# A change to a kernel

A Trainium2 kernel in Tile for eight cores. Each change is traced through the code before it is run; then its result is given, and at the end why.

## The inputs

From the reference program:

~~~python
kernel_name = 'mk_seq_postln_d1_jaxref_r4_8d1ddb'
~~~

The reference program's inputs, by name, type and shape, before any split over the cores:

~~~text
L0_attn_x: bfloat16 [4, 1024, 512]
L0_attn_Wq: bfloat16 [512, 1024]
L0_attn_Wk: bfloat16 [512, 256]
L0_attn_Wv: bfloat16 [512, 256]
L0_attn_Wo: bfloat16 [1024, 512]
L0_attn_lambda_q1: bfloat16 [32]
L0_attn_lambda_k1: bfloat16 [32]
L0_attn_lambda_q2: bfloat16 [32]
L0_attn_lambda_k2: bfloat16 [32]
L0_attn_gn_w: bfloat16 [1024]
L0_attn_gn_b: bfloat16 [1024]
L0_ffn_W_up: bfloat16 [2048, 512]
L0_ffn_W_gate: bfloat16 [2048, 512]
L0_ffn_W_down: bfloat16 [512, 2048]
~~~

## The kernel

This version passes the check below. Lines that stand in the diff are not repeated here, as marked.

~~~python
# ... lines 1 to 16 stand in the diff
    return {
        "L0_attn_Wq": (None, j),
        "L0_attn_Wk": (None, j),
        "L0_attn_Wv": (None, j),
        "L0_attn_gn_w": (j,),
        "L0_attn_gn_b": (j,),
        "L0_ffn_W_up": (r, None),
        "L0_ffn_W_gate": (r, None),
        "L0_ffn_W_down": (None, r),
    }
def _tables():
# ... lines 28 to 41 stand in the diff
    out = outs[0]
    cossin_np, rotid_np, blk_np = _tables()
    cs_d = nc.inline_tensor(cossin_np, name="cs_tab")
    ri_d = nc.inline_tensor(rotid_np, name="ri_tab")
    bo_d = nc.inline_tensor(blk_np, name="bo_tab")
    with (
        tc.tile_pool(name="const", bufs=1) as cp,
        tc.tile_pool(name="big", bufs=5) as bp,
# ... lines 50 to 166 stand in the diff
            nc.vector.tensor_scalar(out=sc[:], in0=pw[:, 0:3], scalar1=1e-8, scalar2=None, op0=ALU.add)
            th = cp.tile([128, 2, 3], F32, name="wth")
            nc.vector.tensor_scalar(out=th[:, 0, :], in0=sc[:], scalar1=0.5, scalar2=None, op0=ALU.mult)
            nc.vector.tensor_scalar(out=th[:, 1, :], in0=sc[:], scalar1=-0.5, scalar2=None, op0=ALU.mult)
# ... lines 171 to 253 stand in the diff
            pg = psM.tile([128, 512], F32, tag="m", name=f"pg{b}")
            nc.tensor.matmul(pg[:, 0:4], lhsT=bones[:], rhs=mv[:].rearrange("p a b -> p (a b)"), start=True, stop=True)
            gs = cp.tile([128, 2, 2], F32, name=f"gs{b}")
            nc.vector.tensor_copy(out=gs[:].rearrange("p a b -> p (a b)"), in_=pg[:, 0:4])
            gv = cp.tile([128, 2], F32, name=f"gv{b}")
            nc.vector.tensor_tensor(out=gv[:], in0=gs[:, :, 0], in1=gs[:, :, 0], op=ALU.mult)
            nc.vector.tensor_tensor(out=gv[:], in0=gs[:, :, 1], in1=gv[:], op=ALU.subtract)
            nc.vector.tensor_scalar(out=gv[:], in0=gv[:], scalar1=1e-5, scalar2=None, op0=ALU.add)
            nc.gpsimd.tensor_tensor(out=gv[:], in0=gv[:], in1=neghalf[:], op=ALU.pow)
            ga = cp.tile([128, 2], F32, name=f"ga{b}")
            nc.vector.tensor_tensor(out=ga[:], in0=gv[:], in1=gn08[:, 0, :], op=ALU.mult)
# ... lines 265 to 271 stand in the diff
                    in0=OT[:, blk, :].rearrange("p (r t) -> p r t", r=8),
# ... lines 273 to 283 stand in the diff
            mv = wp.tile([128, 2], F32, tag="lnmv", name=f"lnmv{nm}")
            nc.vector.bn_aggr(out=mv[:], in_=st[:])
            rs = wp.tile([128, 1], F32, tag="lnrs", name=f"lnrs{nm}")
# ... lines 287 to 339 stand in the diff
~~~

## The check

Each version is built for the chip and then run in the instruction-level simulator with its race detector on. The run must end, and the outputs must be finite and agree with the reference within bounds. A version can fail by a data race, a semaphore race, a deadlock, NaN or inf, wrong values, a read of memory that it has not written, or a refusal by the build. The simulator fills memory that was never written with NaN and refuses most reads of bytes that still belong to an earlier tile. Tile gives a tile its slot at its first write; tiles of one tag take their slots in the order in which the code first writes them, while other ready work may be reordered; a deadlock over slots is found when the kernel is built.

## Change 1, to the kernel above

~~~diff
--- before.py
+++ after.py
@@ -1,16 +1,21 @@
 import math
+import ml_dtypes
 import numpy as np
 import concourse.bass as bass
 import concourse.tile as tile
 from concourse import mybir
 BF = mybir.dt.bfloat16
 F32 = mybir.dt.float32
+I32 = mybir.dt.int32
 ACT = mybir.ActivationFunctionType
 ALU = mybir.AluOpType
 AX = mybir.AxisListType
+ENG = mybir.EngineType
 GROUP = [list(range(8))]
 T = 1024
 SCALE = 1.0 / math.sqrt(32.0)
+RL_LO = 1e-30
+RL_HI = 1e20
 def input_shard_spec():
     j = ("core_b", "hbm")
     r = ("core_a", "core_b", "hbm")
@@ -28,14 +33,15 @@
     d = np.arange(128) % 32
     inv = 1.0 / 10000.0 ** ((d // 2) * 2 / 32.0)
     ang = inv[:, None] * np.arange(T)[None, :]
-    cossin = np.concatenate([np.cos(ang), np.sin(ang)], axis=1).astype(np.float32)
+    cossin = np.concatenate([np.cos(ang), np.sin(ang)], axis=1)
     rot = np.zeros((128, 128), np.float32)
     for p in range(0, 128, 2):
         rot[p + 1, p] = -1.0
         rot[p, p + 1] = 1.0
     ident = np.eye(128, dtype=np.float32)
     blk = np.kron(np.eye(2), np.ones((64, 64))).astype(np.float32) / 64.0
-    return cossin, np.concatenate([rot, ident], axis=1), blk
+    bf = ml_dtypes.bfloat16
+    return cossin.astype(bf), np.concatenate([rot, ident], axis=1).astype(bf), blk
 def kernel(tc, ins, outs):
     nc = tc.nc
     x = ins["L0_attn_x"]
@@ -50,117 +56,154 @@
         tc.tile_pool(name="work", bufs=2) as wp,
         tc.tile_pool(name="psS", bufs=3, space=bass.MemoryType.PSUM) as psS,
         tc.tile_pool(name="psM", bufs=2, space=bass.MemoryType.PSUM) as psM,
+        tc.manual_schedule(engines={ENG.PE, ENG.Activation, ENG.Pool}),
     ):
         pid = nc.sync.partition_id()
-        xt = []
-        for b in range(2):
-            xb = bp.tile([128, 8, 512], BF, tag="big", name=f"x{b}")
-            xt.append(xb)
+        rotid = cp.tile([128, 256], BF, name="rotid")
+        nc.scalar.dma_start(out=rotid[:], in_=ri_d[:, :])
+        rot = rotid[:, 0:128]
+        ident = rotid[:, 128:256]
+        xt = [bp.tile([128, 8, 512], BF, tag="big", name="x0"), None]
         def load_x(b):
             src = x[bass.ds((pid // 4) * 2 + b, 1), :, :].rearrange("o (n p) d -> p (o n) d", p=128)
             for h in range(4):
                 nc.sync.dma_start(out=xt[b][:, 2 * h : 2 * h + 2, :], in_=src[:, 2 * h : 2 * h + 2, :])
-        load_x(0)
-        rotid = cp.tile([128, 256], BF, name="rotid")
-        nc.gpsimd.dma_start(out=rotid[:], in_=ri_d[:, :])
-        rot = rotid[:, 0:128]
-        ident = rotid[:, 128:256]
+        wk1 = cp.tile([128, 4, 64], BF, name="wk1")
+        nc.scalar.dma_start(out=wk1[:], in_=ins["L0_attn_Wk"][:, :].rearrange("(k p) f -> p k f", p=128))
         wq = cp.tile([128, 4, 256], BF, name="wq")
         nc.scalar.dma_start(out=wq[:], in_=ins["L0_attn_Wq"][:, :].rearrange("(k p) f -> p k f", p=128))
-        wk = cp.tile([128, 4, 2, 64], BF, name="wk")
-        for c in range(2):
-            nc.scalar.dma_start(out=wk[:, :, c, :], in_=ins["L0_attn_Wk"][:, :].rearrange("(k p) f -> p k f", p=128))
+        load_x(0)
+        cs = cp.tile([128, 2, T], BF, name="cs")
+        for h in range(2):
+            nc.sync.dma_start(out=cs[:, :, h * 512 : (h + 1) * 512], in_=cs_d[:, :].rearrange("p (c t) -> p c t", c=2)[:, :, h * 512 : (h + 1) * 512])
         wv = cp.tile([128, 4, 64], BF, name="wv")
-        nc.scalar.dma_start(out=wv[:], in_=ins["L0_attn_Wv"][:, :].rearrange("(k p) f -> p k f", p=128))
-        cs = cp.tile([128, 2 * T], BF, name="cs")
-        nc.gpsimd.dma_start(out=cs[:], in_=cs_d[:, :])
-        bones = cp.tile([128, 128], F32, name="bones")
-        nc.sync.dma_start(out=bones[:], in_=bo_d[:, :])
+        nc.sync.dma_start(out=wv[:], in_=ins["L0_attn_Wv"][:, :].rearrange("(k p) f -> p k f", p=128))
         wnat = bp.tile([128, 4, 1024], BF, tag="big", name="wnat")
         wu_n = wnat[:, 0, :].rearrange("p (n d) -> p n d", n=2)
         wg_n = wnat[:, 1, :].rearrange("p (n d) -> p n d", n=2)
         wd_n = wnat[:, 2, :].rearrange("p (n d) -> p n d", n=4)
-        nc.scalar.dma_start(out=wu_n, in_=ins["L0_ffn_W_up"][:, :].rearrange("(n p) d -> p n d", p=128))
-        nc.scalar.dma_start(out=wg_n, in_=ins["L0_ffn_W_gate"][:, :].rearrange("(n p) d -> p n d", p=128))
-        nc.scalar.dma_start(out=wd_n, in_=ins["L0_ffn_W_down"][:, :].rearrange("(n p) e -> p n e", p=128))
+        nc.sync.dma_start(out=wu_n, in_=ins["L0_ffn_W_up"][:, :].rearrange("(n p) d -> p n d", p=128))
+        nc.sync.dma_start(out=wg_n, in_=ins["L0_ffn_W_gate"][:, :].rearrange("(n p) d -> p n d", p=128))
+        nc.sync.dma_start(out=wd_n, in_=ins["L0_ffn_W_down"][:, :].rearrange("(n p) e -> p n e", p=128))
         lam4 = cp.tile([128, 4, 32], BF, name="lam4")
         for n, k in enumerate(("q1", "k1", "q2", "k2")):
             nc.sync.dma_start(out=lam4[:, n, :], in_=ins["L0_attn_lambda_" + k][None, :].to_broadcast([128, 32]))
+        xt[1] = bp.tile([128, 8, 512], BF, tag="big", name="x1")
+        load_x(1)
         gnwb = cp.tile([128, 2, 2], BF, name="gnwb")
         nc.sync.dma_start(out=gnwb[:, 0, :], in_=ins["L0_attn_gn_w"][:].rearrange("(b p) -> p b", p=128))
         nc.sync.dma_start(out=gnwb[:, 1, :], in_=ins["L0_attn_gn_b"][:].rearrange("(b p) -> p b", p=128))
-        load_x(1)
+        bones = cp.tile([128, 128], F32, name="bones")
+        nc.sync.dma_start(out=bones[:], in_=bo_d[:, :])
         wo = cp.tile([128, 8, 512], BF, name="wo")
-        nc.scalar.dma_start(out=wo[:], in_=ins["L0_attn_Wo"][:, :].rearrange("(k p) d -> p k d", p=128))
+        nc.sync.dma_start(out=wo[:], in_=ins["L0_attn_Wo"][:, :].rearrange("(k p) d -> p k d", p=128))
         xres = cp.tile([128, 4, 512], BF, name="xres")
         nc.sync.dma_start(out=xres[:], in_=x[:, bass.ds(pid * 128, 128), :].rearrange("b p d -> p b d"))
+        warm = cp.tile([128, 512], BF, name="warm")
+        nc.vector.memset(warm[:], 0.0)
         neghalf = cp.tile([128, 2], F32, name="neghalf")
         nc.gpsimd.memset(neghalf[:], -0.5)
-        lprod = cp.tile([128, 2, 32], F32, name="lprod")
-        nc.vector.tensor_tensor(out=lprod[:], in0=lam4[:, 0:4:2, :], in1=lam4[:, 1:4:2, :], op=ALU.mult)
-        lsum = cp.tile([128, 2], F32, name="lsum")
-        nc.vector.tensor_reduce(out=lsum[:], in_=lprod[:], axis=AX.X, op=ALU.add)
-        lexp = cp.tile([128, 2], F32, name="lexp")
-        nc.scalar.activation(out=lexp[:], in_=lsum[:], func=ACT.Exp)
-        nlam = cp.tile([128, 1], F32, name="nlam")
-        nc.vector.tensor_tensor(out=nlam[:], in0=lexp[:, 1:2], in1=lexp[:, 0:1], op=ALU.subtract)
-        nc.vector.tensor_scalar(out=nlam[:], in0=nlam[:], scalar1=-0.2, scalar2=None, op0=ALU.add)
-        gn08 = cp.tile([128, 2, 2], F32, name="gn08")
-        nc.vector.tensor_scalar(out=gn08[:], in0=gnwb[:], scalar1=0.8, scalar2=None, op0=ALU.mult)
-        qk = {}
-        vaug = {}
-        def project(b, evac_act):
+        onesf = cp.tile([128, 128], F32, name="onesf")
+        nc.gpsimd.memset(onesf[:], 1.0 / (2048 * 512))
+        one1 = cp.tile([128, 1], F32, name="one1")
+        nc.gpsimd.memset(one1[:], 1.0)
+        vaug = []
+        for b in range(2):
+            va = cp.tile([128, 8, 65], BF, name=f"va{b}")
+            nc.gpsimd.memset(va[:, :, 64:65], 1.0)
+            vaug.append(va)
+        wk = cp.tile([128, 4, 2, 64], BF, name="wk")
+        for c in range(2):
+            nc.vector.tensor_copy(out=wk[:, :, c, :], in_=wk1[:])
+        pwarm = psS.tile([128, 2, 512], F32, tag="S", name="pwarm")
+        for n in range(10):
+            nc.tensor.matmul(pwarm[:, n % 2, :], lhsT=warm[:, 0:128], rhs=warm[:], start=True, stop=True)
+        qk = [cp.tile([128, 3, T], BF, name=f"qr{b}") for b in range(2)]
+        def project_units(b, dense):
             xT = bp.tile([128, 4, T], BF, tag="big", name=f"xT{b}")
-            for n in range(8):
+            qr, va = qk[b], vaug[b]
+            state = {}
+            def xpose(n):
                 pt = psM.tile([128, 4, 128], BF, tag="m", name=f"pt{b}_{n}")
                 for k in range(4):
                     nc.tensor.transpose(pt[:, k, :], xt[b][:, n, k * 128 : (k + 1) * 128], ident)
-                if evac_act and n % 2:
+                if dense and n % 2:
                     nc.scalar.copy(out=xT[:, :, n * 128 : (n + 1) * 128], in_=pt[:])
                 else:
                     nc.vector.tensor_copy(out=xT[:, :, n * 128 : (n + 1) * 128], in_=pt[:])
-            va = cp.tile([128, 8, 65], BF, name=f"va{b}")
-            nc.gpsimd.memset(va[:, :, 64:65], 1.0)
-            qr = cp.tile([128, 3, T], BF, name=f"qr{b}")
-            for h in range(2):
-                ts = slice(h * 512, (h + 1) * 512)
-                for blk in (2, 0, 1):
+            def proj(h, blk):
+                if dense:
                     pp = psS.tile([128, 2, 512], F32, tag="S", name=f"pp{b}{h}{blk}")
+                    dst, rdst = pp[:, 0, :], pp[:, 1, :]
+                else:
+                    pp = psM.tile([128, 512], F32, tag="m", name=f"pp{b}{h}{blk}")
+                    dst, rdst = pp[:], None
+                for k in range(4):
+                    w = wk[:, k, :, :] if blk == 2 else wq[:, k, blk * 128 : (blk + 1) * 128]
+                    nc.tensor.matmul(dst, lhsT=w, rhs=xT[:, k, h * 512 : (h + 1) * 512], start=(k == 0), stop=(k == 3))
+                qs = wp.tile([128, 512], BF, tag="qs", bufs=3, name=f"qs{b}{h}{blk}")
+                if dense:
+                    nc.scalar.copy(out=qs[:], in_=dst)
+                else:
+                    nc.vector.tensor_copy(out=qs[:], in_=dst)
+                t1 = wp.tile([128, 512], BF, tag="t1", name=f"t1{b}{h}{blk}")
+                eng = nc.vector if dense else nc.gpsimd
+                eng.tensor_tensor(out=t1[:], in0=qs[:], in1=cs[:, 0, h * 512 : h * 512 + 512], op=ALU.mult)
+                state[h, blk] = (qs, t1, rdst)
+            def rope(h, blk):
+                qs, t1, pr = state.pop((h, blk))
+                if pr is None:
+                    prt = psM.tile([128, 512], F32, tag="m", name=f"pr{b}{h}{blk}")
+                    pr = prt[:]
+                nc.tensor.matmul(pr, lhsT=rot, rhs=qs[:], start=True, stop=True)
+                t2 = wp.tile([128, 512], BF, tag="t2", name=f"t2{b}{h}{blk}")
+                nc.vector.tensor_tensor(out=t2[:], in0=pr, in1=cs[:, 1, h * 512 : h * 512 + 512], op=ALU.mult)
+                nc.vector.tensor_tensor(out=qr[:, blk, h * 512 : (h + 1) * 512], in0=t1[:], in1=t2[:], op=ALU.add)
+            def vproj(half):
+                if half == 0:
+                    state["pv"] = psM.tile([128, 8, 64], F32, tag="m", name=f"pv{b}")
+                pv = state["pv"]
+                for n in range(4 * half, 4 * half + 4):
                     for k in range(4):
-                        w = wk[:, k, :, :] if blk == 2 else wq[:, k, blk * 128 : (blk + 1) * 128]
-                        nc.tensor.matmul(pp[:, 0, :], lhsT=w, rhs=xT[:, k, ts], start=(k == 0), stop=(k == 3))
-                    qs = wp.tile([128, 512], BF, tag="qs", name=f"qs{b}{h}{blk}")
-                    if evac_act:
-                        nc.scalar.copy(out=qs[:], in_=pp[:, 0, :])
-                    else:
-                        nc.vector.tensor_copy(out=qs[:], in_=pp[:, 0, :])
-                    nc.tensor.matmul(pp[:, 1, :], lhsT=rot, rhs=qs[:], start=True, stop=True)
-                    t1 = wp.tile([128, 512], BF, tag="t1", name=f"t1{b}{h}{blk}")
-                    nc.vector.tensor_tensor(out=t1[:], in0=qs[:], in1=cs[:, h * 512 : h * 512 + 512], op=ALU.mult)
-                    t2 = wp.tile([128, 512], BF, tag="t2", name=f"t2{b}{h}{blk}")
-                    nc.vector.tensor_tensor(out=t2[:], in0=pp[:, 1, :], in1=cs[:, T + h * 512 : T + h * 512 + 512], op=ALU.mult)
-                    nc.vector.tensor_tensor(out=qr[:, blk, ts], in0=t1[:], in1=t2[:], op=ALU.add)
-                if h == 0:
-                    pv = psM.tile([128, 8, 64], F32, tag="m", name=f"pv{b}")
-                    for n in range(8):
-                        for k in range(4):
-                            nc.tensor.matmul(pv[:, n, :], lhsT=xT[:, k, n * 128 : (n + 1) * 128], rhs=wv[:, k, :], start=(k == 0), stop=(k == 3), skip_group_check=True)
+                        nc.tensor.matmul(pv[:, n, :], lhsT=xT[:, k, n * 128 : (n + 1) * 128], rhs=wv[:, k, :], start=(n == 0 and k == 0), stop=(k == 3), skip_group_check=True)
+                if half == 1:
                     nc.vector.tensor_copy(out=va[:, :, 0:64], in_=pv[:])
-            qk[b] = qr
-            vaug[b] = va
-        def ternary():
+            def vboth():
+                vproj(0)
+                vproj(1)
+            order = [lambda n=n: xpose(n) for n in range(4)]
+            seq = [(h, blk) for h in range(2) for blk in (2, 0, 1)]
+            for n, (h, blk) in enumerate(seq):
+                if n == 1:
+                    order += [lambda n=n: xpose(n) for n in range(4, 8)] if not dense else []
+                order.append(lambda h=h, blk=blk: proj(h, blk))
+                if n >= 1:
+                    order.append(lambda p=seq[n - 1]: rope(*p))
+                if dense and n < 4:
+                    order.append(lambda n=n: xpose(4 + n))
+                if n == 3:
+                    order.append(vboth)
+            order.append(lambda p=seq[-1]: rope(*p))
+            if dense:
+                xp = [f for f in order]
+            return order
+        W = {}
+        def ternary_abs():
             part = cp.tile([128, 3], F32, name="wpart")
             for n in range(3):
                 nc.scalar.activation(out=wnat[:, 3, :], in_=wnat[:, n, :], func=ACT.Abs, accum_out=part[:, n : n + 1])
+            W["part"] = part
+        def ternary_gather():
             allp = cp.tile([128, 8, 3], F32, name="allp")
             with tc.collective(replica_groups=GROUP, shared_outs=[allp[:]], sems=1) as cc:
                 (s0,) = cc.sems
-                inc = cc.remote_dma_broadcast_einops(allp[:], part[:], remote_sem=s0, repeat="R p f -> S p R f")
-                cc.wait_inc(s0, inc, acquire=[allp[:]])
+                inc = cc.remote_dma_broadcast_einops(allp[:], W["part"][:], remote_sem=s0, repeat="R p f -> S p R f")
+                W["pend"] = lambda: cc.wait_inc(s0, inc, acquire=[allp[:]])
+                W["pend"]()
+            W["allp"] = allp
+        def ternary_scale():
             tot = cp.tile([128, 3], F32, name="wtot")
-            nc.vector.tensor_reduce(out=tot[:], in_=allp[:].rearrange("p r f -> p f r"), axis=AX.X, op=ALU.add)
-            onesf = cp.tile([128, 128], F32, name="onesf")
-            nc.gpsimd.memset(onesf[:], 1.0 / (2048 * 512))
+            nc.vector.tensor_reduce(out=tot[:], in_=W["allp"][:].rearrange("p r f -> p f r"), axis=AX.X, op=ALU.add)
             pw = psM.tile([128, 512], F32, tag="m", name="pw")
             nc.tensor.matmul(pw[:, 0:3], lhsT=onesf[:], rhs=tot[:], start=True, stop=True)
             sc = cp.tile([128, 3], F32, name="wsc")
@@ -171,83 +214,154 @@
             ssum = cp.tile([128, 1], F32, name="ssum")
             nc.vector.tensor_tensor(out=ssum[:], in0=sc[:, 1:2], in1=sc[:, 2:3], op=ALU.mult)
             nc.vector.tensor_tensor(out=ssum[:], in0=ssum[:], in1=th[:, 0, 0:1], op=ALU.mult)
-            wsend = bp.tile([128, 3072], BF, tag="big", name="wsend")
-            for n in range(3):
-                w = wnat[:, n, :]
-                a = wp.tile([128, 1024], BF, tag="wa", bufs=1, name=f"wa{n}")
-                c = wp.tile([128, 1024], BF, tag="wc", bufs=1, name=f"wc{n}")
-                tq = wp.tile([128, 1024], BF, tag="wt", bufs=1, name=f"wt{n}")
-                nc.vector.tensor_scalar(out=a[:], in0=w, scalar1=th[:, 0, n : n + 1], scalar2=None, op0=ALU.is_gt)
-                nc.vector.tensor_scalar(out=c[:], in0=w, scalar1=th[:, 1, n : n + 1], scalar2=None, op0=ALU.is_lt)
-                nc.vector.tensor_tensor(out=tq[:], in0=a[:], in1=c[:], op=ALU.subtract)
-                na, nb = (2, 4) if n < 2 else (4, 2)
-                ws = wsend[:, n * 1024 : (n + 1) * 1024].rearrange("p (k a c) -> p k a c", k=nb, a=na)
-                for i in range(na):
-                    pt = psM.tile([128, 4, 128], BF, tag="m", name=f"wtp{n}{i}")
-                    for k in range(nb):
-                        nc.tensor.transpose(pt[:, k, :], tq[:, i * nb * 128 + k * 128 : i * nb * 128 + (k + 1) * 128], ident)
-                    nc.vector.tensor_copy(out=ws[:, :, i, :], in_=pt[:, 0:nb, :])
+            W["th"], W["ssum"] = th, ssum
+            W["wsend"] = bp.tile([128, 3072], BF, tag="big", name="wsend")
+        def ternary_quant(n):
+            w, c, th = wnat[:, n, :], wnat[:, 3, :], W["th"]
+            nc.vector.tensor_scalar(out=c, in0=w, scalar1=th[:, 1, n : n + 1], scalar2=None, op0=ALU.is_lt)
+            nc.vector.scalar_tensor_tensor(out=w, in0=w, scalar=th[:, 0, n : n + 1], in1=c, op0=ALU.is_gt, op1=ALU.subtract)
+        def ternary_pose(n, half):
+            tq = wnat[:, n, :]
+            na, nb = (2, 4) if n < 2 else (4, 2)
+            ws = W["wsend"][:, n * 1024 : (n + 1) * 1024].rearrange("p (k a c) -> p a k c", k=nb, a=na)
+            ni = na // 2
+            pt = psM.tile([128, ni, nb, 128], BF, tag="m", name=f"wtp{n}{half}")
+            for i in range(ni):
+                for k in range(nb):
+                    s = ((half * ni + i) * nb + k) * 128
+                    nc.tensor.transpose(pt[:, i, k, :], tq[:, s : s + 128], ident)
+            nc.vector.tensor_copy(out=ws[:, half * ni : (half + 1) * ni, :, :], in_=pt[:])
+        def ternary_send():
             wall = cp.tile([128, 8, 3072], BF, name="wall")
             with tc.collective(replica_groups=GROUP, shared_outs=[wall[:]], sems=1) as cc:
                 (s0,) = cc.sems
-                inc = cc.remote_dma_broadcast_einops(wall[:], wsend[:], remote_sem=s0, repeat="R p f -> S p R f")
+                inc = cc.remote_dma_broadcast_einops(wall[:], W["wsend"][:], remote_sem=s0, repeat="R p f -> S p R f")
                 cc.wait_inc(s0, inc, acquire=[wall[:]])
-            return wall, th, ssum
-        def attention(b):
+            W["wall"] = wall
+        OTs = [bp.tile([128, 2, T], BF, tag="OT", bufs=2, name=f"OT{b}") for b in range(2)]
+        bst = [cp.tile([128, 2, 2, 6], F32, name=f"bst{b}") for b in range(2)]
+        rls = [cp.tile([128, 16, 4], F32, name=f"rl{b}") for b in range(2)]
+        Os = {}
+        steps = []
+        for b in range(2):
+            for i in range(8):
+                for blk in range(2):
+                    for j0 in range(0, i + 1, 4):
+                        steps.append((b, i, blk, j0, min(4, i + 1 - j0)))
+        NS = len(steps)
+        Stile, etile, accs = {}, {}, {}
+        def scores(u):
+            b, i, blk, j0, n = steps[u]
+            qr = qk[b]
+            S = [psS.tile([128, 2, 512], F32, tag="S", name=f"S{u}_{p}") for p in range(2)]
+            for jj in range(n):
+                j = j0 + jj
+                for rg in range(4):
+                    ps = slice(rg * 32, rg * 32 + 32)
+                    nc.tensor.matmul(
+                        S[rg // 2][:, rg % 2, jj * 128 : (jj + 1) * 128],
+                        lhsT=qr[ps, 2, j * 128 : (j + 1) * 128],
+                        rhs=qr[ps, blk, i * 128 : (i + 1) * 128],
+                        start=True, stop=True, skip_group_check=True,
+                    )
+            Stile[u] = S
+        def exps(u, p):
+            b, i, blk, j0, n = steps[u]
+            e = wp.tile([128, 2, 512], BF, tag="e", bufs=6, name=f"e{u}_{p}")
+            nc.scalar.activation(out=e[:, :, 0 : n * 128], in_=Stile[u][p][:, :, 0 : n * 128], func=ACT.Exp, scale=SCALE)
+            if j0 + n == i + 1:
+                dg = e[:, :, (n - 1) * 128 : n * 128]
+                nc.gpsimd.affine_select(out=dg, in_=dg, pattern=[[0, 2], [1, 128]], compare_op=ALU.is_ge, fill=0.0, base=0, channel_multiplier=-1)
+            etile[u, p] = e
+        def av(u, p):
+            b, i, blk, j0, n = steps[u]
+            if j0 == 0 and p == 0:
+                accs[b, i, blk] = psM.tile([128, 4, 65], F32, tag="m", name=f"acc{b}{i}{blk}")
+            acc = accs[b, i, blk]
+            e = etile.pop((u, p))
+            for jj in range(n):
+                for m in range(2):
+                    nc.tensor.matmul(
+                        acc[:, 2 * p + m, :],
+                        lhsT=e[:, m, jj * 128 : (jj + 1) * 128],
+                        rhs=vaug[b][:, j0 + jj, :],
+                        start=(j0 == 0 and jj == 0 and p == 0 and m == 0),
+                        stop=(j0 + jj == i),
+                        skip_group_check=True,
+                    )
+            if p == 1 and j0 + n == i + 1:
+                finish_block(b, i, blk, acc, "")
+        def finish_block(b, i, blk, acc, sfx):
+            if blk == 0:
+                Os[b, i] = wp.tile([128, 2, 128], BF, tag="O" + sfx, bufs=1 if sfx else 3, name=f"O{b}{i}{sfx}")
+            O = Os[b, i]
+            rl = rls[b][:, 2 * i + blk, :]
+            nc.vector.reciprocal(out=rl, in_=acc[:, :, 64])
+            nrm = wp.tile([128, 2, 2, 64], F32, tag="nrm" + sfx, bufs=1 if sfx else 2, name=f"nrm{b}{i}{blk}{sfx}")
+            nc.vector.tensor_tensor(out=nrm[:].rearrange("p a m f -> p (a m) f"), in0=acc[:, :, 0:64], in1=rl[:, :, None].to_broadcast([128, 4, 64]), op=ALU.mult)
+            nc.vector.scalar_tensor_tensor(
+                out=O[:, blk, :].rearrange("p (a f) -> p a f", a=2),
+                in0=nrm[:, :, 1, :], scalar=nlam[:, 0:1], in1=nrm[:, :, 0, :], op0=ALU.mult, op1=ALU.add,
+            )
+        def transpose_O(b, i, sfx=""):
+            O, OT = Os.pop((b, i)), OTs[b]
+            po = psM.tile([128, 2, 128], BF, tag="m", name=f"po{b}{i}{sfx}")
+            for blk in range(2):
+                nc.tensor.transpose(po[:, blk, :], O[:, blk, :], ident)
+            nc.vector.tensor_copy(out=OT[:, :, i * 128 : (i + 1) * 128], in_=po[:])
+            if i % 4 == 3:
+                for blk in range(2):
+                    nc.vector.bn_stats(out=bst[b][:, blk, i // 4, :], in_=OT[:, blk, (i - 3) * 128 : (i + 1) * 128])
+        def guard(b):
+            ext = cp.tile([128, 2], F32, name=f"ext{b}")
+            flat = rls[b][:].rearrange("p a m -> p (a m)")
+            nc.vector.tensor_reduce(out=ext[:, 0:1], in_=flat, axis=AX.X, op=ALU.min)
+            nc.vector.tensor_reduce(out=ext[:, 1:2], in_=flat, axis=AX.X, op=ALU.max)
+            nc.vector.tensor_scalar(out=ext[:, 0:1], in0=ext[:, 0:1], scalar1=RL_LO, scalar2=None, op0=ALU.is_lt)
+            bad = cp.tile([128, 1], F32, name=f"bad{b}")
+            nc.vector.scalar_tensor_tensor(out=bad[:], in0=ext[:, 1:2], scalar=RL_HI, in1=ext[:, 0:1], op0=ALU.is_gt, op1=ALU.add)
+            pb = psM.tile([1, 1], F32, tag="m", name=f"pb{b}")
+            nc.tensor.matmul(pb[:], lhsT=bad[:], rhs=one1[:], start=True, stop=True)
+            flag = cp.tile([1, 1], I32, name=f"flag{b}")
+            nc.vector.tensor_copy(out=flag[:], in_=pb[:])
+            rv = nc.values_load(flag[0:1, 0:1], min_val=0, max_val=128)
+            with tc.If(rv > 0):
+                exact_attention(b)
+        def exact_attention(b):
             qr, va = qk[b], vaug[b]
-            OT = bp.tile([128, 2, T], BF, tag="OT", bufs=1, name=f"OT{b}")
-            bst = cp.tile([128, 2, 2, 6], F32, name=f"bst{b}")
+            sx = bp.tile([128, 1024], F32, tag="big", name=f"xs{b}")
+            xe = bp.tile([128, 2, 1024], BF, tag="big", name=f"xe{b}")
+            mx = wp.tile([128, 1], F32, tag="xm", bufs=1, name=f"xm{b}")
             for i in range(8):
-                O = wp.tile([128, 2, 128], BF, tag="O", name=f"O{b}{i}")
+                L = (i + 1) * 128
                 for blk in range(2):
-                    acc = psM.tile([128, 4, 65], F32, tag="m", name=f"acc{b}{i}{blk}")
-                    for j0 in range(0, i + 1, 4):
-                        n = min(4, i + 1 - j0)
-                        S = [psS.tile([128, 2, 512], F32, tag="S", name=f"S{b}{i}{blk}{j0}{p}") for p in range(2)]
-                        for jj in range(n):
-                            j = j0 + jj
-                            for rg in range(4):
-                                ps = slice(rg * 32, rg * 32 + 32)
-                                nc.tensor.matmul(
-                                    S[rg // 2][:, rg % 2, jj * 128 : (jj + 1) * 128],
-                                    lhsT=qr[ps, 2, j * 128 : (j + 1) * 128],
-                                    rhs=qr[ps, blk, i * 128 : (i + 1) * 128],
-                                    start=True, stop=True, skip_group_check=True,
-                                )
-                        for p in range(2):
-                            e = wp.tile([128, 2, 512], BF, tag="e", bufs=6, name=f"e{b}{i}{blk}{j0}{p}")
-                            nc.scalar.activation(out=e[:, :, 0 : n * 128], in_=S[p][:, :, 0 : n * 128], func=ACT.Exp, scale=SCALE)
-                            if j0 + n == i + 1:
-                                dg = e[:, :, (n - 1) * 128 : n * 128]
-                                nc.gpsimd.affine_select(out=dg, in_=dg, pattern=[[0, 2], [1, 128]], compare_op=ALU.is_ge, fill=0.0, base=0, channel_multiplier=-1)
-                            for jj in range(n):
-                                for m in range(2):
-                                    nc.tensor.matmul(
-                                        acc[:, 2 * p + m, :],
-                                        lhsT=e[:, m, jj * 128 : (jj + 1) * 128],
-                                        rhs=va[:, j0 + jj, :],
-                                        start=(j0 == 0 and jj == 0 and p == 0 and m == 0),
-                                        stop=(j0 + jj == i),
-                                        skip_group_check=True,
-                                    )
-                    rl = wp.tile([128, 4, 1], F32, tag="rl", name=f"rl{b}{i}{blk}")
-                    nc.vector.reciprocal(out=rl[:], in_=acc[:, :, 64:65])
-                    nrm = wp.tile([128, 2, 2, 64], F32, tag="nrm", name=f"nrm{b}{i}{blk}")
-                    nc.vector.tensor_tensor(out=nrm[:].rearrange("p a m f -> p (a m) f"), in0=acc[:, :, 0:64], in1=rl[:].to_broadcast([128, 4, 64]), op=ALU.mult)
-                    nc.vector.scalar_tensor_tensor(
-                        out=O[:, blk, :].rearrange("p (a f) -> p a f", a=2),
-                        in0=nrm[:, :, 1, :], scalar=nlam[:, 0:1], in1=nrm[:, :, 0, :], op0=ALU.mult, op1=ALU.add,
-                    )
-                po = psM.tile([128, 2, 128], BF, tag="m", name=f"po{b}{i}")
-                for blk in range(2):
-                    nc.tensor.transpose(po[:, blk, :], O[:, blk, :], ident)
-                nc.vector.tensor_copy(out=OT[:, :, i * 128 : (i + 1) * 128], in_=po[:])
-                if i % 4 == 3:
-                    for blk in range(2):
-                        nc.vector.bn_stats(out=bst[:, blk, i // 4, :], in_=OT[:, blk, (i - 3) * 128 : (i + 1) * 128])
+                    acc = psM.tile([128, 4, 65], F32, tag="m", name=f"xacc{b}{i}{blk}")
+                    for rg in range(4):
+                        ps = slice(rg * 32, rg * 32 + 32)
+                        nm = f"{b}{i}{blk}{rg}"
+                        for s0 in range(0, L, 512):
+                            s1 = min(L, s0 + 512)
+                            Sx = psM.tile([128, 512], F32, tag="m", name=f"xS{nm}{s0}")
+                            nc.tensor.matmul(Sx[:, 0 : s1 - s0], lhsT=qr[ps, blk, i * 128 : (i + 1) * 128], rhs=qr[ps, 2, s0:s1], start=True, stop=True)
+                            nc.vector.tensor_copy(out=sx[:, s0:s1], in_=Sx[:, 0 : s1 - s0])
+                        dg = sx[:, L - 128 : L]
+                        nc.gpsimd.affine_select(out=dg, in_=dg, pattern=[[-1, 128]], compare_op=ALU.is_ge, fill=-3.0e38, base=0, channel_multiplier=1)
+                        nc.vector.tensor_reduce(out=mx[:], in_=sx[:, 0:L], axis=AX.X, op=ALU.max)
+                        nc.vector.tensor_scalar(out=sx[:, 0:L], in0=sx[:, 0:L], scalar1=mx[:, 0:1], scalar2=None, op0=ALU.subtract)
+                        nc.scalar.activation(out=xe[:, 0, 0:L], in_=sx[:, 0:L], func=ACT.Exp, scale=SCALE)
+                        pt = psM.tile([128, 8, 128], BF, tag="m", name=f"xp{nm}")
+                        for j in range(i + 1):
+                            nc.tensor.transpose(pt[:, j, :], xe[:, 0, j * 128 : (j + 1) * 128], ident)
+                        nc.vector.tensor_copy(out=xe[:, 1, 0:L], in_=pt[:, 0 : i + 1, :].rearrange("p a b -> p (a b)"))
+                        for j in range(i + 1):
+                            nc.tensor.matmul(acc[:, rg, :], lhsT=xe[:, 1, j * 128 : (j + 1) * 128], rhs=va[:, j, :], start=(rg == 0 and j == 0), stop=(j == i), skip_group_check=True)
+                    finish_block(b, i, blk, acc, "x")
+                transpose_O(b, i, "x")
+        def group_norm_send(b):
+            OT = OTs[b]
             mv = cp.tile([128, 2, 2], F32, name=f"mv{b}")
             for blk in range(2):
-                nc.vector.bn_aggr(out=mv[:, blk, :], in_=bst[:, blk, :, :].rearrange("p a b -> p (a b)"))
+                nc.vector.bn_aggr(out=mv[:, blk, :], in_=bst[b][:, blk, :, :].rearrange("p a b -> p (a b)"))
             sq = cp.tile([128, 2, 1], F32, name=f"sq{b}")
             nc.vector.tensor_tensor(out=sq[:], in0=mv[:, :, 0:1], in1=mv[:, :, 0:1], op=ALU.mult)
             nc.vector.tensor_tensor(out=mv[:, :, 1:2], in0=mv[:, :, 1:2], in1=sq[:], op=ALU.add)
@@ -265,7 +379,7 @@
             gc = cp.tile([128, 2], F32, name=f"gc{b}")
             nc.vector.tensor_tensor(out=gc[:], in0=gs[:, :, 0], in1=ga[:], op=ALU.mult)
             nc.vector.tensor_tensor(out=gc[:], in0=gn08[:, 1, :], in1=gc[:], op=ALU.subtract)
-            snd = bp.tile([128, 8, 256], BF, tag="snd", bufs=1, name=f"snd{b}")
+            snd = bp.tile([128, 8, 256], BF, tag="snd", bufs=2, name=f"snd{b}")
             for blk in range(2):
                 nc.vector.tensor_scalar(
                     out=snd[:, :, blk * 128 : (blk + 1) * 128],
@@ -273,11 +387,16 @@
                     scalar1=ga[:, blk : blk + 1], scalar2=gc[:, blk : blk + 1], op0=ALU.mult, op1=ALU.add,
                 )
             rcv = cp.tile([128, 8, 256], BF, name=f"rcv{b}")
-            with tc.collective(replica_groups=GROUP, shared_outs=[rcv[:]], sems=1) as cc:
-                (s0,) = cc.sems
-                inc = cc.remote_dma_broadcast_einops(rcv[:], snd[:], remote_sem=s0, rearrange="R p S f -> S p R f")
+            col = tc.collective(replica_groups=GROUP, shared_outs=[rcv[:]], sems=1)
+            cc = col.__enter__()
+            (s0,) = cc.sems
+            inc = cc.remote_dma_broadcast_einops(rcv[:], snd[:], remote_sem=s0, rearrange="R p S f -> S p R f")
+            rcvs[b] = rcv
+            def arrive():
                 cc.wait_inc(s0, inc, acquire=[rcv[:]])
-            return rcv
+                col.__exit__(None, None, None)
+            return arrive
+        rcvs = {}
         def layernorm(u, o, nm):
             st = wp.tile([128, 6], F32, tag="lnst", name=f"lnst{nm}")
             nc.vector.bn_stats(out=st[:], in_=u)
@@ -287,53 +406,162 @@
             nc.vector.tensor_scalar(out=rs[:], in0=mv[:, 1:2], scalar1=1e-5, scalar2=None, op0=ALU.add)
             nc.gpsimd.tensor_tensor(out=rs[:], in0=rs[:], in1=neghalf[:, 0:1], op=ALU.pow)
             nc.vector.tensor_scalar(out=o, in0=u, scalar1=mv[:, 0:1], scalar2=rs[:, 0:1], op0=ALU.subtract, op1=ALU.mult)
-        def ffn(b, rcv):
-            x1 = cp.tile([128, 2, 512], BF, name=f"x1{b}")
-            x1T = cp.tile([128, 4, 256], BF, name=f"x1T{b}")
-            for g in range(2):
-                py = psM.tile([128, 512], F32, tag="m", name=f"py{b}{g}")
-                for k in range(8):
+        class Ffn:
+            def __init__(self, b):
+                self.b = b
+                self.x1 = cp.tile([128, 2, 512], BF, name=f"x1{b}")
+                self.x1T = cp.tile([128, 4, 256], BF, name=f"x1T{b}")
+                self.hid = None
+                self.y2 = cp.tile([128, 2, 512], BF, name=f"y2{b}")
+                self.oall = {}
+            def wo_half(self, g, half):
+                b, rcv = self.b, rcvs[self.b]
+                if half == 0:
+                    self.py = psM.tile([128, 512], F32, tag="m", name=f"py{b}{g}")
+                for k in range(4 * half, 4 * half + 4):
                     s, blk = g * 4 + k // 2, k % 2
-                    nc.tensor.matmul(py[:], lhsT=rcv[:, s, blk * 128 : (blk + 1) * 128], rhs=wo[:, k, :], start=(k == 0), stop=(k == 7))
-                u = wp.tile([128, 512], F32, tag="u", name=f"u{b}{g}")
-                nc.vector.tensor_tensor(out=u[:], in0=py[:], in1=xres[:, 2 * g + b, :], op=ALU.add)
-                layernorm(u[:], x1[:, g, :], f"a{b}{g}")
+                    nc.tensor.matmul(self.py[:], lhsT=rcv[:, s, blk * 128 : (blk + 1) * 128], rhs=wo[:, k, :], start=(k == 0), stop=(k == 7))
+                if half == 1:
+                    u = wp.tile([128, 512], F32, tag="u", name=f"u{b}{g}")
+                    nc.vector.tensor_tensor(out=u[:], in0=self.py[:], in1=xres[:, 2 * g + b, :], op=ALU.add)
+                    layernorm(u[:], self.x1[:, g, :], f"a{b}{g}")
+            def pose(self, g):
+                b = self.b
                 pt = psM.tile([128, 4, 128], BF, tag="m", name=f"px{b}{g}")
                 for k in range(4):
-                    nc.tensor.transpose(pt[:, k, :], x1[:, g, k * 128 : (k + 1) * 128], ident)
-                nc.vector.tensor_copy(out=x1T[:, :, g * 128 : (g + 1) * 128], in_=pt[:])
-            hid = bp.tile([128, 16, 256], BF, tag="big", name=f"hid{b}")
-            for r in range(8):
-                pu = psS.tile([128, 2, 512], F32, tag="S", name=f"pu{b}{r}")
+                    nc.tensor.transpose(pt[:, k, :], self.x1[:, g, k * 128 : (k + 1) * 128], ident)
+                nc.vector.tensor_copy(out=self.x1T[:, :, g * 128 : (g + 1) * 128], in_=pt[:])
+            def expert(self, r, eb, dense):
+                b, wall, th_ = self.b, W["wall"], W["th"]
+                if self.hid is None:
+                    self.hid = bp.tile([128, 16, 256], BF, tag="big", name=f"hid{b}")
+                nb = 2 if dense else 1
+                N = nb * 256
+                if dense:
+                    pu = psS.tile([128, 2, 512], F32, tag="S", name=f"pu{b}{r}")
+                else:
+                    pu = psM.tile([128, 2, 256], F32, tag="m", name=f"pu{b}{r}{eb}")
                 for w in range(2):
-                    for eb in range(2):
+                    for q in range(nb):
                         for k in range(4):
-                            o = w * 1024 + k * 256 + eb * 128
-                            nc.tensor.matmul(pu[:, w, eb * 256 : (eb + 1) * 256], lhsT=wall[:, r, o : o + 128], rhs=x1T[:, k, :], start=(k == 0), stop=(k == 3), skip_group_check=True)
-                th = wp.tile([128, 512], F32, tag="th", name=f"th{b}{r}")
-                nc.scalar.activation(out=th[:], in_=pu[:, 0, :], func=ACT.Tanh, scale=wth[:, 0, 0:1])
-                ug = wp.tile([128, 512], F32, tag="ug", name=f"ug{b}{r}")
-                nc.vector.scalar_tensor_tensor(out=ug[:], in0=th[:], scalar=1.0, in1=pu[:, 0, :], op0=ALU.add, op1=ALU.mult)
-                nc.vector.tensor_tensor(out=hid[:, 2 * r : 2 * r + 2, :].rearrange("p a t -> p (a t)"), in0=ug[:], in1=pu[:, 1, :], op=ALU.mult)
-            y2 = cp.tile([128, 2, 512], BF, name=f"y2{b}")
-            for g in range(2):
-                pd = psM.tile([128, 512], F32, tag="m", name=f"pd{b}{g}")
-                for k in range(16):
-                    nc.tensor.matmul(pd[:], lhsT=hid[:, k, g * 128 : (g + 1) * 128], rhs=wall[:, k // 2, 2048 + (k % 2) * 512 : 2048 + (k % 2) * 512 + 512], start=(k == 0), stop=(k == 15))
-                z = wp.tile([128, 512], F32, tag="u", name=f"z{b}{g}")
-                nc.vector.scalar_tensor_tensor(out=z[:], in0=pd[:], scalar=ssum[:, 0:1], in1=x1[:, g, :], op0=ALU.mult, op1=ALU.add)
-                layernorm(z[:], y2[:, g, :], f"b{b}{g}")
-            oall = bp.tile([128, 8, 1024], BF, tag="oall", bufs=1, name=f"oall{b}")
-            with tc.collective(replica_groups=GROUP, shared_outs=[oall[:]], sems=1) as cc:
+                            o = w * 1024 + k * 256 + (eb + q) * 128
+                            nc.tensor.matmul(
+                                pu[:, w, q * 256 : (q + 1) * 256], lhsT=wall[:, r, o : o + 128], rhs=self.x1T[:, k, :],
+                                start=(k == 0 and (dense or w == 0) and (q == 0)), stop=(k == 3), skip_group_check=True,
+                            )
+                th = wp.tile([128, 512], F32, tag="th", name=f"th{b}{r}{eb}")
+                nc.scalar.activation(out=th[:, 0:N], in_=pu[:, 0, :], func=ACT.Tanh, scale=th_[:, 0, 0:1])
+                ug = wp.tile([128, 512], F32, tag="ug", name=f"ug{b}{r}{eb}")
+                nc.vector.scalar_tensor_tensor(out=ug[:, 0:N], in0=th[:, 0:N], scalar=1.0, in1=pu[:, 0, :], op0=ALU.add, op1=ALU.mult)
+                nc.vector.tensor_tensor(out=self.hid[:, 2 * r + eb : 2 * r + eb + nb, :].rearrange("p a t -> p (a t)"), in0=ug[:, 0:N], in1=pu[:, 1, :], op=ALU.mult)
+            def down(self, g, quarter):
+                b, wall = self.b, W["wall"]
+                if quarter == 0:
+                    self.pd = psM.tile([128, 512], F32, tag="m", name=f"pd{b}{g}")
+                for k in range(4 * quarter, 4 * quarter + 4):
+                    nc.tensor.matmul(self.pd[:], lhsT=self.hid[:, k, g * 128 : (g + 1) * 128], rhs=wall[:, k // 2, 2048 + (k % 2) * 512 : 2048 + (k % 2) * 512 + 512], start=(k == 0), stop=(k == 15))
+                if quarter == 3:
+                    z = wp.tile([128, 512], F32, tag="u", name=f"z{b}{g}")
+                    nc.vector.scalar_tensor_tensor(out=z[:], in0=self.pd[:], scalar=W["ssum"][:, 0:1], in1=self.x1[:, g, :], op0=ALU.mult, op1=ALU.add)
+                    layernorm(z[:], self.y2[:, g, :], f"b{b}{g}")
+            def gather_out(self, g):
+                oall = bp.tile([128, 8, 512], BF, tag="big", name=f"oall{self.b}{g}")
+                col = tc.collective(replica_groups=GROUP, shared_outs=[oall[:]], sems=1)
+                cc = col.__enter__()
                 (s0,) = cc.sems
-                inc = cc.remote_dma_broadcast_einops(oall[:], y2[:].rearrange("p a b -> p (a b)"), remote_sem=s0, repeat="R p f -> S p R f")
-                cc.wait_inc(s0, inc, acquire=[oall[:]])
-            for g in range(2):
-                nc.sync.dma_start(out=out[2 * g + b, :, :].rearrange("(r p) d -> p r d", p=128), in_=oall[:, :, g * 512 : (g + 1) * 512])
-        project(0, True)
-        wall, wth, ssum = ternary()
-        rcv0 = attention(0)
-        project(1, False)
-        rcv1 = attention(1)
-        ffn(0, rcv0)
-        ffn(1, rcv1)
+                inc = cc.remote_dma_broadcast_einops(oall[:], self.y2[:, g, :], remote_sem=s0, repeat="R p f -> S p R f")
+                def store():
+                    cc.wait_inc(s0, inc, acquire=[oall[:]])
+                    col.__exit__(None, None, None)
+                    nc.sync.dma_start(out=out[2 * g + self.b, :, :].rearrange("(r p) d -> p r d", p=128), in_=oall[:])
+                return store
+        p0 = project_units(0, True)
+        for f in p0:
+            f()
+        lprod = cp.tile([128, 2, 32], F32, name="lprod")
+        nc.vector.tensor_tensor(out=lprod[:], in0=lam4[:, 0:4:2, :], in1=lam4[:, 1:4:2, :], op=ALU.mult)
+        lsum = cp.tile([128, 2], F32, name="lsum")
+        nc.vector.tensor_reduce(out=lsum[:], in_=lprod[:], axis=AX.X, op=ALU.add)
+        lexp = cp.tile([128, 2], F32, name="lexp")
+        nc.scalar.activation(out=lexp[:], in_=lsum[:], func=ACT.Exp)
+        nlam = cp.tile([128, 1], F32, name="nlam")
+        nc.vector.tensor_tensor(out=nlam[:], in0=lexp[:, 1:2], in1=lexp[:, 0:1], op=ALU.subtract)
+        nc.vector.tensor_scalar(out=nlam[:], in0=nlam[:], scalar1=-0.2, scalar2=None, op0=ALU.add)
+        gn08 = cp.tile([128, 2, 2], F32, name="gn08")
+        nc.vector.tensor_scalar(out=gn08[:], in0=gnwb[:], scalar1=0.8, scalar2=None, op0=ALU.mult)
+        ternary_abs()
+        ffn0, ffn1 = Ffn(0), Ffn(1)
+        fill = []
+        scores(0)
+        pending = {}
+        for u in range(NS):
+            b, i, blk, j0, n = steps[u]
+            exps(u, 0)
+            exps(u, 1)
+            if u == 1:
+                ternary_gather()
+                p1 = project_units(1, False)
+                fill += p1[:4]
+                fill += [ternary_scale]
+                rest = [lambda n=n, h=h: ternary_pose(n, h) for n in range(3) for h in range(2)]
+                quant = [lambda n=n: ternary_quant(n) for n in range(3)]
+                mid = []
+                for q in range(3):
+                    mid += [quant[q], rest[2 * q], rest[2 * q + 1]]
+                mid.append(ternary_send)
+                body = p1[4:]
+                while body or mid:
+                    if body:
+                        fill.append(body.pop(0))
+                    if mid:
+                        fill.append(mid.pop(0))
+            if u + 1 < NS:
+                scores(u + 1)
+            if u > 0:
+                av(u - 1, 1)
+                pb, pi, pblk, pj0, pn = steps[u - 1]
+                if pblk == 1 and pj0 + pn == pi + 1:
+                    fill.insert(0, lambda pb=pb, pi=pi: transpose_O(pb, pi))
+            if u == 27:
+                guard(0)
+                pending[0] = group_norm_send(0)
+            if u == 30:
+                pending.pop(0)()
+                for g in range(2):
+                    fill += [lambda g=g, h=h: ffn0.wo_half(g, h) for h in range(2)]
+                fill += [lambda: ffn0.pose(0), lambda: ffn0.pose(1)]
+                fill += [lambda r=r, e=e: ffn0.expert(r, e, False) for r in range(8) for e in range(2)]
+            left = 24 - u if u < 24 else 1
+            take = max(1, -(-len(fill) // max(1, left))) if u < 24 else 1
+            for _ in range(take):
+                if fill:
+                    fill.pop(0)()
+            av(u, 0)
+        av(NS - 1, 1)
+        transpose_O(1, 7)
+        for f in fill[:2]:
+            f()
+        fill = fill[2:]
+        guard(1)
+        arrive1 = group_norm_send(1)
+        for f in fill:
+            f()
+        for g in range(2):
+            for q in range(4):
+                ffn0.down(g, q)
+        arrive1()
+        for g in range(2):
+            for h in range(2):
+                ffn1.wo_half(g, h)
+        st00 = ffn0.gather_out(0)
+        st00()
+        st01 = ffn0.gather_out(1)
+        st01()
+        ffn1.pose(0)
+        ffn1.pose(1)
+        for r in range(8):
+            ffn1.expert(r, 0, True)
+        for g in range(2):
+            for q in range(4):
+                ffn1.down(g, q)
+            ffn1.gather_out(g)()
~~~

### Trace

1. Hunks in order.
 - Header and tables: `ml_dtypes`, `I32`, `ENG`, `RL_LO`, `RL_HI`; the tables become bf16 on the host.
 - Pools: `tc.manual_schedule` fixes order on PE, Activation and Pool. Loads move to sync/scalar queues; `wk1` feeds `wk`; new `warm`, `one1`; `cs` becomes `[128, 2, T]`.
 - `project` becomes units; `ternary` is split and quantises inside `wnat`.
 - Attention becomes a 48-step pipeline over tags "S" (3 slots of 2 banks) and "m" (2 slots of 1 bank). `guard` and `exact_attention` add an `If`.
 - `group_norm_send` returns `arrive`; `snd` and `OT` get 2 slots.
 - FFN becomes a class; `oall` moves to tag "big"; the main sequence drains a `fill` list.

2. Do the loads still match dtype? `cs_d` was cast by a gpsimd DMA; only gpsimd may cast, by the Trainium skill's page on DMA. Now `return cossin.astype(bf), ...astype(bf), blk` makes `cs_d` and `ri_d` bf16, so sync and scalar copy without a cast; `bones` stays F32 to F32. `cs[:, 0, ...]` is the cosine and `cs[:, 1, ...]` the sine, matching the `(c t)` concatenation. Both halves of T are loaded. `wk` is written for c = 0 and 1 from `wk1` before any `proj`.

3. PSUM total: psS 3×2 banks, psM 2×1, eight in all. `pwarm` is written ten times, each with `start=True`, and never read; its slot goes back after the last matmul.

4. Can dense projection exhaust "S"? `proj(n+1)` precedes `rope(n)`, so two `pp` tiles live at once and `proj(n+2)` follows `rope(n)`: three slots suffice. "qs" has 3, "t1" 2, with the same lag of one. Nothing starves.

5. Does `vproj` with `start=(n == 0 and k == 0)` lose sums? `pv` is one 2 KiB bank. The first matmul clears all its bits, so each later n at k=0 overwrites its own 64 columns and k=1..3 add. This is the idiom the Trainium skill's PSUM page allows. Non-dense `expert`: `pu` is one bank and only w=0, k=0 starts; w=1 finds clear bits. Dense: w picks a bank and q=0 starts it; q=1 uses the other columns. All sums survive.

6. Steps: each b gives 8 single steps for i<4 and 16 for i=4..7, so 24; NS=48, and b=1 begins at u=24. At u=1 `fill` receives 4 + 1 + 27 = 32 units (21 project units, `ternary_scale`, 10 ternary). At u=23 `left` is 1, so everything is popped.

7. Does `scores(24)`, issued at u=23 before that pop, read unwritten `qk[1]`? It needs columns 0..127 of blk 2 and 0, that is `rope(0,2)` and `rope(0,0)`. The list alternates body and mid for 20 entries and ends with body 10..16: `rope(0,1)`, `vboth`, `proj(1,0)`, `rope(1,2)`, `proj(1,1)`, `rope(1,0)`, `rope(1,1)`. With 23 rounds for 32 units plus transposes, only the last one or two stay for u=23, both h=1. `scores(25)` comes at u=24, after all. `av(24,0)` reads `va1`, written by `vboth`. The reads are covered.

8. Is "S" enough in attention? `exps(u,0)` and `exps(u,1)` precede `scores(u+1)`, which needs two slots: one is free and one follows an exp already ahead in Activation order. The PE waits only on earlier work.

9. Can "m" deadlock, with only two slots? Early fill units each take at most one tile and evacuate it before the next, so an open `acc` plus one slot serves them. `wo_half` keeps `py` across pops, so it is walked out. At u=30 `transpose_O(1, 2)` is inserted in front and popped. u=31: `wo_half(0,0)` opens `py`; `av(31,0)` opens `acc`; two live. u=32: `av(31,1)` finishes `acc`, `transpose_O(1,3)` takes that slot and copies out; `av(32,0)` opens the next `acc`. u=33: `wo_half(0,1)` uses the held `py` and frees it. u=34: `av(33,1)` ends that block, `wo_half(1,0)` opens `py`, `av(34,0)` opens `acc`. u=35: `wo_half(1,1)` frees `py`. u=36: the block closes, then `transpose_O(1,4)`. A third live tile never appears. Afterwards `pose` and `expert` take one each.

10. `guard(0)` at u=27 runs after `av(26,1)`, whose block (i=1, blk 0) is complete, and before `av(27,0)`, so no "m" tile is open. Inside, `acc` is held while `Sx`, then `pt`, use the other slot in turn. `guard(1)` follows `transpose_O(1, 7)` and two whole experts. The flag path is `bad` F32, a 1×1 matmul, an int32 copy and `values_load`; all 16×4 entries of `rls[b]` are written by then, as `transpose_O(0,7)` popped at u=24 follows block (7,1).

11. Tag "big", five slots, in first-write order: x0, wnat, x1, xT0, xT1, then wsend in x0's released place. Then xs0, xe0 (xT0, wnat, x1 or xT1 are finished by u=23), hid0, xs1, xe1, oall00, oall01, hid1, oall10, oall11. At `guard(1)` only `hid0` is held. Largest size is 8 KiB, as before; `oall` loses its own 16 KiB while `OT` and `snd` each grow 4 KiB.

12. Ternary values: `c = w < -th`, then `w = (w > th) - c`, the old difference. Scratch `wnat[:, 3, :]` is last written by Abs on ACT before, a tracked dependency. For n=2, ni=2, nb=2: s = ((half·2+i)·2+k)·128, and `ws[:, a, k, c]` takes `pt[:, i, k]`, the same placement as the old `ws[:, :, i, :]`.

13. Collectives: are two open at once? `group_norm_send(0)` opens at u=27 and `pending.pop(0)()` closes at u=30, with `ternary_send` gone by u=23. `group_norm_send(1)` is open over experts and downs only, closed by `arrive1()` before `gather_out`. Each core sends before its own wait, and the order is identical on all cores. How `tc.collective` treats an explicit `__enter__` the Trainium skill does not say.

14. Operands: Pool's `t1` reads `qs` and `cs`, both SBUF. Vector ops with PSUM have one PSUM input: `nrm` (acc, rl), `ug` (th, pu). `fill` at the end: 22 units, 13 popped by u=47, nine remaining, all run before `ffn0.down`, so `hid` is complete.

15. Weighing: no fault found. The riskiest access is `py` held across two pops beside `acc` and `po`; the completing `av(31,1)` before `transpose_O(1,3)` closes it. The residue is the builder's treatment of the `If` under manual scheduling and of collectives held open. The forecast is that it should pass.

Verdict before the run: it passes the check (chance of passing: 77 in 100).

### Result

The version read memory that it had not written, or went out of bounds.

~~~text
concourse.bass_interp.WorkerFailure: Worker process crashed during simulation: 1 (exit code 1), 2 (exit code 1), 3 (exit code 1), 4 (exit code 1), 5 (exit code 1), 6 (exit code 1), 7 (exit code 1), 8 (exit code 1)
Worker 1 raised RuntimeError: Attempt to read data for sbuf tensor xT0_186 (id: 34) accessed memory that's partially uninitialized
(The other workers' errors are in this exception's `raised`, and on stderr.)
~~~

## Trying a fix

Worker 1 says that a read of `xT0_186`, the transposed activations of b=0, touches bytes never written. `xpose(n)` writes columns 128n to 128n+127 of every k, and `proj(h, blk)` reads 512 columns from 512h. In the dense list `xpose(0)` to `xpose(3)` come first, then `xpose(4 + n)` follows the proj of entry n. Entry 3 of `seq` is (1, 2), so `proj(1, 2)` reads 512..1023 while `xpose(7)`, the writer of 896..1023, is appended after it. The change's `if dense and n < 4` placement set this off. All four blocks must precede `proj(1, 2)`; putting each `xpose(4 + n)` before its proj supplies that and keeps the interleaving. The non-dense list adds blocks 4..7 at n == 1, and `vboth` follows them in both lists, so neither needs mending.

~~~diff
--- before.py
+++ after.py
@@ -177,9 +177,9 @@
                 if n == 1:
                     order += [lambda n=n: xpose(n) for n in range(4, 8)] if not dense else []
+                if dense and n < 4:
+                    order.append(lambda n=n: xpose(4 + n))
                 order.append(lambda h=h, blk=blk: proj(h, blk))
                 if n >= 1:
                     order.append(lambda p=seq[n - 1]: rope(*p))
-                if dense and n < 4:
-                    order.append(lambda n=n: xpose(4 + n))
                 if n == 3:
                     order.append(vboth)
~~~

With `xpose(7)` ahead of `proj(1, 2)`, all 1024 columns are written before the second half is read. Each `pt` is copied out before another "m" tile is needed, and the lag between proj and rope is unchanged, so the counts of "S", "qs" and "t1" stay and no space is added. The simulation stopped early, so the `If` under manual scheduling and the collectives held open remain untested; they are the main risk. Chance of passing: 73 in 100.

The patched version passed the check.

The pass confirms that the missing write of columns 896 to 1023 was the failure. The patch cures it, though it was not run on a chip. It moves more than needed: `xpose(4)` now precedes `proj(0, 2)`, which reads blocks 0 to 3. Only `xpose(7)` had to move. "Each `pt` is copied out before another "m" tile is needed" holds only in the order of the code: "m" has two slots, so the next `pt` may be filled while the last is still being copied out. Whether the `If` arm ran is not shown.

## Why change 1 failed

Tile orders accesses as the code traces them: a read that precedes the first write of its bytes gets no wait on that write; the later copy can only wait for the read. The earlier kernel's `for n in range(8):` finished every transpose before any projection.

A chip would be harmed (not run): by the code, the PE would multiply leftover SBUF bytes into the key projection of those tokens, and nothing recomputes them.

The trace in hindsight. No step expanded the dense list of `project_units(0, True)`. Step 4 quoted its order as "`proj(n+1)` precedes `rope(n)`" but counted only PSUM and work slots, leaving `xpose(4 + n)` out. Step 7 checked write-before-read only for the b=1 list, where `if n == 1` places `xpose` 4 to 7 before the second `proj`, and step 2 checked only the loaded tables and `wk`. That the dense interleave supplied `xT` in time was assumed. Step 15 is therefore wrong in its forecast and in calling the held `py` the riskiest access.

Writing out four passes would have shown it: at n=3 the appended entries are `proj(1, 2)`, `rope(0, 1)`, `xpose(7)`, `vboth`.

Step 13 also speaks of each core's "own wait"; `cc.wait_inc` by default executes nothing and holds later accesses to the buffers in `acquire=`. The recounted unit and step totals (21 project units, 32 fill units, 48 steps, nine left over) hold.

To carry over. When producers are interleaved with consumers through a list of closures, write out each variant of the list (here dense and non-dense) and check that every column range a consumer slices has all its producers earlier in the list.
